# A change to a kernel

A Trainium2 kernel in raw Bass. Each change is traced through the code before it is run; then its result is given, and at the end why.

## The inputs

The reference program's inputs, by name, type and shape:

~~~text
x: float32 [4, 512, 512]
ctx_1024: float32 [4, 512, 256]
L0_xattn_in_proj_w: float32 [512, 256]
L0_xattn_conv_w: float32 [512, 4]
L0_xattn_conv_b: float32 [512]
L0_xattn_x_proj_w: float32 [48, 512]
L0_xattn_dt_proj_w: float32 [512, 16]
L0_xattn_dt_proj_b: float32 [512]
L0_xattn_A_log: float32 [512, 16]
L0_xattn_D: float32 [512]
L0_ffn_norm_w: float32 [512]
L0_ffn_gate_w: float32 [32, 512]
L0_ffn_w13: float32 [32, 512, 512]
L0_ffn_w2: float32 [32, 256, 512]
L0_ffn_shared_gate_w: float32 [512, 256]
L0_ffn_shared_up_w: float32 [512, 256]
L0_ffn_shared_down_w: float32 [256, 512]
L1_xattn_in_proj_w: float32 [512, 256]
L1_xattn_conv_w: float32 [512, 1, 4]
L1_xattn_conv_b: float32 [512]
L1_xattn_x_proj_w: float32 [48, 512]
L1_xattn_dt_proj_w: float32 [512, 16]
L1_xattn_dt_proj_b: float32 [512]
L1_xattn_A_log: float32 [512, 16]
L1_xattn_D: float32 [512]
L1_ffn_Wg: float32 [512, 8]
L1_ffn_bg: float32 [8]
L1_ffn_Wgate: float32 [6, 512, 256]
L1_ffn_bgate: float32 [6, 256]
L1_ffn_Wup: float32 [6, 512, 256]
L1_ffn_bup: float32 [6, 256]
L1_ffn_Wdown: float32 [6, 256, 512]
L1_ffn_bdown: float32 [6, 512]
L1_ffn_Ws_up: float32 [512, 512]
L1_ffn_bs_up: float32 [512]
L1_ffn_Ws_down: float32 [512, 512]
L1_ffn_bs_down: float32 [512]
L2_xattn_Wq: float32 [128, 256]
L2_xattn_bq: float32 [128]
L2_xattn_Wk: float32 [128, 256]
L2_xattn_bk: float32 [128]
L2_ffn_router_w: float32 [64, 512]
L2_ffn_w_gate: float32 [64, 512, 192]
L2_ffn_w_up: float32 [64, 512, 192]
L2_ffn_w_down: float32 [64, 192, 512]
L3_xattn_Wq: float32 [512, 2048]
L3_xattn_Wk: float32 [256, 2048]
L3_xattn_Wv: float32 [256, 2048]
L3_xattn_Wo: float32 [2048, 512]
L3_xattn_gq: float32 [128]
L3_xattn_gk: float32 [128]
L3_ffn_weight1: bfloat16 [1408, 512]
L3_ffn_weight2: bfloat16 [1408, 512]
L3_ffn_weight3: bfloat16 [512, 1408]
~~~

## The kernel

This version passes the check below. Parts that the changes do not touch are left out, as marked.

~~~python
from contextlib import ExitStack
import concourse.bass as bass
from concourse import mybir
F32 = mybir.dt.float32
BF16 = mybir.dt.bfloat16
I32 = mybir.dt.int32
U32 = mybir.dt.uint32
ACT = mybir.ActivationFunctionType
ALU = mybir.AluOpType
AX = mybir.AxisListType
P = 128
B = 4
L = 512
D = 512
T = B * L
NT = T // P
LT = L // P
KD = D // P
DC = 256
KC = DC // P
NS = 16
DR = 16
LN_EPS = 1e-5
EXP_FLOOR = -87.33654
ds = bass.ds
# ... lines 26 to 31 left out
    def sb(self, name, shape, dt=F32):
        return self.ctx.enter_context(self.nc.sbuf_tensor(f"{self.name}_{name}", shape, dt))
    def ps(self, name, shape, dt=F32):
        return self.ctx.enter_context(self.nc.psum_tensor(f"{self.name}_{name}", shape, dt))
    def sem(self, name):
        s = self.ctx.enter_context(self.nc.semaphore(f"{self.name}_{name}"))
        self.sems.append(s)
        return s
# ... lines 40 to 51 left out
class Own:
    def __init__(self, eng, sem):
        self.eng, self.sem, self.base, self.n = eng, sem, 0, 0
    def turn(self, i, per):
        self.start, self.per = self.base + self.n, per
        self.base, self.n = self.start + i * per, 0
    def turns_over(self, count):
        assert self.n == self.per, (self.n, self.per)
        self.base, self.n = self.start + count * self.per, 0
    def step(self, ins):
        ins.then_inc(self.sem, 1)
        self.n += 1
    def settle(self):
        self.eng.wait_ge(self.sem, self.base + self.n + 1)
    def link(self, ins):
        self.step(ins)
        self.settle()
def take_wait(eng, sem):
    eng.sem_inc(sem, 1)
def channels_first(ap):
    return ap.rearrange("(k p) n -> p k n", p=P)
def layer_norm(nc, g, name, zT=None, rms_weight=None, z_dram=None, router=None, keep_stats=None):
    with Stage(nc, name) as st:
# ... lines 75 to 82 left out
        own_dve = st.sem("own_dve")
        own_act = st.sem("own_act")
# ... lines 85 to 96 left out
        with st.block() as block:
            @block.sync
            def _(sp):
                if rms:
                    sp.dma_start(w_sb[:], rms_weight.rearrange("(a n) -> a n", a=1).broadcast_to([P, D])).then_inc(consts_in, 16)
# ... lines 102 to 157 left out
            def _(act):
                act.wait_ge(own_dve, 3)
                act.wait_ge(var_ready, 2)
                act.activation(std[:], mv[:, :, 1], ACT.Sqrt, bias=eps[:, 0:1]).then_inc(std_ready, 1)
                if rms:
                    act.wait_ge(var_ready, 3)
                    act.wait_ge(std_ready, 2)
                    act.activation(std2[:], std2[:], ACT.Sqrt, bias=eps[:, 1:2]).then_inc(std_ready, 1)
                if zT is None:
                    return
                with act.Fori(0, NT // 2) as i:
                    for s in range(2):
                        act.wait_ge(turned[s], i + 2)
                        if router:
                            router.wait_for_reader(act, i, s)
                            act.activation(zTs[:, s, :], psT[:, s, :], ACT.Copy).then_inc(router.zTs_ready, 1)
                        act.activation(zT[:, :, ds((i * 2 + s) * P, P)],
                                       psT[:, s, :].rearrange("p (k n) -> p k n", k=KD), ACT.Copy).then_inc(taken[s], 1)
# ... lines 176 to 178 left out
            def _(pe):
                if zT is None:
                    return
                with pe.Fori(0, NT // 2) as i:
                    for s in range(2):
                        pe.wait_ge(z_ready, i * 2 + s + 2)
                        pe.wait_ge(taken[s], i + 1)
                        for k in range(KD):
                            last = pe.transpose(psT[:, s, k * P:(k + 1) * P], z[:, s, k * P:(k + 1) * P], g.ident[:])
# ... lines 188 to 194 left out
class Router:
# ... lines 196 to 221 left out
        self.before = st.sb("before", [P, E])
# ... lines 223 to 241 left out
    def prepare(self, dve, own):
        dve.wait_ge(self.iotas, 4)
        own.step(dve.tensor_copy(self.iota[:], self.iota_i[:]))
        own.step(dve.tensor_copy(self.tok[:], self.row_i[:]))
        own.step(dve.tensor_copy(self.dump[:], self.dump_i[:]))
# ... lines 247 to 261 left out
    def exponentials(self, act, i, s):
        act.wait_ge(self.clamped, i * 2 + s + 2)
        act.activation(self.e_all[:, s, :], self.logits[:, s, :], ACT.Exp,
                       accum_out=self.z_sum[:, s:s + 1]).then_inc(self.exps_done, 1)
        act.activation(self.e_best[:, s, :], self.best[:, s, :], ACT.Exp).then_inc(self.exps_done, 1)
    def choose(self, dve, own, i, s):
# ... lines 268 to 272 left out
        take_wait(dve, self.tick)
        own.link(dve.max(top, lg))
        own.link(dve.tensor_scalar(lg, lg, top[:, 0:1], EXP_FLOOR, ALU.subtract, ALU.max))
        take_wait(dve, self.tick)
        dve.max(top, lg).then_inc(self.clamped, 1)
        dve.wait_ge(self.clamped, n + 2)
        take_wait(dve, self.tick)
        own.link(dve.max_index(self.which[:, s, :], top, lg))
        own.link(dve.tensor_copy(self.small[:, s, 0, :], self.which[:, s, :]))
        own.link(dve.tensor_tensor(self.onehot[:, s, :, :], self.iota[:].unsqueeze(1).broadcast_to([P, K, E]),
                                   v(0).unsqueeze(2).broadcast_to([P, K, E]), ALU.is_equal))
        dve.tensor_reduce(self.mask[:, s, :], self.onehot[:, s, :, :].rearrange("p k e -> p e k"), AX.X, ALU.add).then_inc(self.mask_ready, 1)
        dve.wait_ge(self.mask_ready, n + 2)
        dve.wait_ge(self.counted, n + 2)
        own.step(dve.tensor_tensor(self.before[:], self.before[:], self.mask[:, s, :], ALU.add))
        own.link(dve.tensor_tensor(self.masked[:, s, :, :], self.onehot[:, s, :, :],
                                   self.psC[:, s, 0:E].unsqueeze(1).broadcast_to([P, K, E]), ALU.mult))
        own.link(dve.tensor_reduce(v(1), self.masked[:, s, :, :], AX.X, ALU.add))
        own.step(dve.tensor_scalar(v(2), v(1), float(C - 1), None, ALU.min))
        own.step(dve.tensor_scalar(v(3), v(1), float(C), None, ALU.is_ge))
        own.link(dve.scalar_tensor_tensor(v(4), v(0), float(C), v(1), ALU.mult, ALU.add))
        own.step(dve.scalar_tensor_tensor(g.slot_of[:, ds(n, 1), 0:K].rearrange("p a k -> p (a k)"), v(0), float(C), v(2), ALU.mult, ALU.add))
        own.link(dve.tensor_tensor(v(5), self.dump[:, s, :], v(4), ALU.subtract))
        own.link(dve.tensor_tensor(v(5), v(5), v(3), ALU.mult))
        dve.wait_ge(self.slots_used, i * 2 + 1)
        own.step(dve.tensor_copy(self.tok_i[:, s:s + 1], self.tok[:]))
        own.link(dve.tensor_tensor(self.slot_i[:, s, :], v(4), v(5), ALU.add))
        dve.tensor_scalar(self.tok[:], self.tok[:], float(P), None, ALU.add).then_inc(self.slots_ready, 1)
        dve.wait_ge(self.exps_done, 2 * n + 2 + 1)
        own.link(dve.reciprocal(self.small[:, s, 6, 0:1], self.z_sum[:, s:s + 1]))
        own.link(dve.tensor_scalar(v(5), self.e_best[:, s, 0:K], self.small[:, s, 6, 0:1], None, ALU.mult))
        own.link(dve.tensor_reduce(self.small[:, s, 6, 1:2], v(5), AX.X, ALU.add))
        own.link(dve.tensor_scalar(self.small[:, s, 6, 1:2], self.small[:, s, 6, 1:2], self.eps, None, ALU.add))
        own.link(dve.reciprocal(self.small[:, s, 6, 2:3], self.small[:, s, 6, 1:2]))
        own.link(dve.tensor_scalar(v(5), v(5), self.small[:, s, 6, 2:3], None, ALU.mult))
        w = g.weight_of[:, ds(n, 1), 0:K].rearrange("p a k -> p (a k)")
        if self.keep_overflow:
            own.step(dve.tensor_copy(w, v(5)))
        else:
            own.link(dve.tensor_scalar(v(3), v(3), -1.0, 1.0, ALU.mult, ALU.add))
            own.step(dve.tensor_tensor(w, v(5), v(3), ALU.mult))
    def scatter(self, pool):
        g, E, K, C = self.g, self.E, self.K, self.C
        pool.iota(self.iota_i[:], [[1, E]], base=0, channel_multiplier=0).then_inc(self.iotas, 1)
        pool.iota(self.row_i[:], [[0, 1]], base=0, channel_multiplier=1).then_inc(self.iotas, 1)
        pool.iota(self.dump_i[:], [[P, 2 * K]], base=E * C, channel_multiplier=1).then_inc(self.iotas, 1)
        table = g.slot_token[0:E * C + 2 * K * P]
        pool.dma_start(table.rearrange("(p n) a -> p (n a)", p=P), g.zeros_i[:, 0:E * C // P + 2 * K]).then_inc(self.table_zeroed, 16)
        pool.wait_ge(self.table_zeroed, 16)
        with pool.Fori(0, NT // 2) as i:
            for s in range(2):
                pool.wait_ge(self.slots_ready, i * 2 + s + 2)
                take_wait(pool, self.pool_tick)
                for k in range(K):
                    pool.indirect_dma_start(table, bass.IndirectOffsetOnAxis(ap=self.slot_i[:, s, k:k + 1], axis=0),
                                            self.tok_i[:, s:s + 1], None).then_inc(self.scattered[s], 16)
                pool.wait_ge(self.scattered[s], 16 * K * (i + 1))
# ... lines 330 to 362 stand in the diff
        convolved = st.sem("convolved")
        u_ready = st.sem("u_ready")
# ... lines 365 to 544 stand in the diff
                    for j in range(4):
                        pool.wait_ge(scanned[j % 2], i * 2 + j // 2 + 2)
                        pool.tensor_tensor(h[:, j, :, :], h[:, j, :, :], bc[:, j, 1, :].unsqueeze(1).broadcast_to([P, ET, L]),
                                           ALU.mult).then_inc(weighted[j], 1)
def experts_wide(nc, g, name, E, C, F, w13, w2):
    CT, FT = C // P, F // P
    with Stage(nc, name) as st:
        idx = st.sb("idx", [P, 2, CT], I32)
        wa = st.sb("wa", [P, 2, KD, 2 * F])
        wb = st.sb("wb", [P, 2, FT, D])
        xg = st.sb("xg", [P, 2, CT, D])
        xgT = st.sb("xgT", [P, 2, KD, C])
        act_g = st.sb("act_g", [P, 2, C])
        hT = st.sb("hT", [P, FT, C])
        out = st.sb("out", [P, 2, CT, D])
        psT = st.ps("psT", [P, 2, C])
        psG = st.ps("psG", [P, 2 * FT, C])
        psO = st.ps("psO", [P, 2, D])
        own_act = st.sem("own_act")
        idx_in = st.sems_of("idx_in", 2)
        w_in = st.sems_of("w_in", 2)
        gathered = [g.pool_sem(f"{name}_gathered{i}") for i in range(2)]
        pool_tick = st.sem("pool_tick")
        turned = st.sem("turned")
        xgT_ready = st.sem("xgT_ready")
        gated = st.sem("gated")
# ... lines 571 to 577 left out
        with st.block() as block:
            @block.sync
            def _(sp):
                def load(e, s):
                    sp.dma_start(idx[:, s, :], table[:, ds(e, 1), :].rearrange("p a j -> p (a j)")).then_inc(idx_in[s], 16)
                    sp.dma_start(wa[:, s, :, :], w13[ds(e, 1), :, :].rearrange("e (k p) n -> p (e k) n", p=P)).then_inc(w_in[s], 16)
                    sp.dma_start(wb[:, s, :, :], w2[ds(e, 1), :, :].rearrange("e (k p) n -> p (e k) n", p=P)).then_inc(w_in[s], 16)
                def store(e, s, done):
                    sp.wait_ge(out_ready, done * CT + 1)
# ... lines 587 to 600 left out
            def _(pool):
                with pool.Fori(0, E // 2) as i:
                    for s in range(2):
                        pool.wait_ge(idx_in[s], i * 16 + 16 + 1)
                        pool.wait_ge(turned, i * 8 + 1)
                        take_wait(pool, pool_tick)
# ... lines 607 to 609 left out
            def turns(eng, first, body):
                first(0, 0)
                with eng.Fori(0, E // 2 - 1) as i:
# ... lines 613 to 617 left out
            def _(pe):
                def turn(e, s):
                    pe.wait_ge(gathered[s], (e + 2 - s) * 8 * CT)
                    for k in range(KD):
                        pe.wait_ge(xgT_ready, e * KD + (k if k else 1))
                        for j in range(CT):
                            last = pe.transpose(psT[:, k % 2, j * P:(j + 1) * P], xg[:, s, j, k * P:(k + 1) * P], g.ident[:])
                        last.then_inc(turned, 1)
                def body(e, s, more):
                    pe.wait_ge(w_in[s], (e + 2 - s) * 16 + 1)
# ... lines 628 to 636 left out
                    if more:
                        turn(e + 1, 1 - s)
# ... lines 639 to 645 left out
                turns(pe, turn, body)
            @block.scalar
            def _(act):
                def take(e, s):
                    for k in range(KD):
                        act.wait_ge(turned, e * KD + k + 2)
                        act.activation(xgT[:, s, k, :], psT[:, k % 2, :], ACT.Copy).then_inc(xgT_ready, 1)
                def body(e, s, more):
                    for f in range(FT):
                        act.wait_ge(gated, e * 2 * FT + 2 * f + 2)
                        act.wait_ge(h_ready, e * FT + 1)
                        act.activation(act_g[:, f, :], psG[:, f, :], ACT.Silu).then_inc(silu_done, 1)
                    if more:
# ... lines 659 to 661 left out
            def _(dve):
                def body(e, s, more):
# ... lines 664 to 673 left out
class Gather:
# ... lines 675 to 682 left out
    def rows_of_tiles(self, pool):
        K, idx = self.K, self.idx
        with pool.Fori(0, NT // 2) as i:
            for s in range(2):
# ... lines 687 to 689 left out
                take_wait(pool, self.pool_tick)
# ... lines 691 to 703 left out
def combine(nc, g, name, slots, K):
    with Stage(nc, name) as st:
        gather = Gather(g, st, K, slots)
        own_dve = st.sem("own_dve")
# ... lines 708 to 720 left out
def experts_narrow(nc, g, name, E, C, F, w_gate, w_up, w_down):
    FH, R = F // 2, 4
    with Stage(nc, name) as st:
# ... lines 724 to 737 left out
        w_in = st.sems_of("w_in", R)
# ... lines 739 to 764 left out
        with st.block() as block:
            @block.sync
            def _(sp):
                def load(i, s):
                    e = i * R + s
                    sp.dma_start(idx[:, s, :], table[:, ds(e, 1), :].rearrange("p e a -> p (e a)")).then_inc(idx_in[s], 16)
                    sp.dma_start(wa[:, s, :, 0:F], w_gate[ds(e, 1), :, :].rearrange("e (k p) n -> p (e k) n", p=P)).then_inc(w_in[s], 16)
                    sp.dma_start(wa[:, s, :, F:2 * F], w_up[ds(e, 1), :, :].rearrange("e (k p) n -> p (e k) n", p=P)).then_inc(w_in[s], 16)
                    sp.dma_start(wb[:, s, :, :], w_down[ds(e, 1), :, :].rearrange("e (k p) n -> p (e k) n", p=FH)).then_inc(w_in[s], 16)
# ... lines 774 to 790 left out
            def _(pool):
                def body(i, s):
# ... lines 793 to 795 left out
                    take_wait(pool, pool_tick)
# ... lines 797 to 800 left out
            def _(pe):
# ... lines 802 to 817 left out
                def body(i, s):
                    e = i * R + s
                    pe.wait_ge(w_in[s], i * 48 + 48 + 1)
# ... lines 821 to 839 left out
            def _(act):
                def take_rows(i, s):
# ... lines 842 to 845 left out
                    act.activation(xgT[:, s % 2, :, :].rearrange("p k n -> p (k n)"), psT[:, s % 2, :], ACT.Copy).then_inc(xgT_ready, 1)
                def body(i, s):
# ... lines 848 to 850 left out
                    act.activation(act_g[:], psG[:, s % 2, 0:F], ACT.Silu).then_inc(silu_done, 1)
# ... lines 852 to 874 left out
def combine_and_shared_expert(nc, g, name, slots, K, zT, F, w_gate, w_up, w_down):
    FT, G = F // P, 512
    GT = G // P
    with Stage(nc, name) as st:
# ... lines 879 to 887 left out
        own_dve = st.sem("own_dve")
        w_in = st.sem("w_in")
# ... lines 890 to 893 left out
        added = st.sem("added")
        with st.block() as block:
            @block.sync
            def _(sp):
                for dst, src in ((wg, w_gate), (wu, w_up), (wd, w_down)):
                    sp.dma_start(dst[:], channels_first(src)).then_inc(w_in, 16)
# ... lines 900 to 903 left out
            def _(pe):
                pe.wait_ge(w_in, 49)
                with pe.Fori(0, T // G) as i:
# ... lines 907 to 914 left out
                    for j in range(GT):
                        pe.wait_ge(added, (i * GT + j - 1 if j else i * GT) + 1)
# ... lines 917 to 921 left out
            def _(act):
                with act.Fori(0, T // G) as i:
                    for f in range(FT):
                        act.wait_ge(gated, i * 2 * FT + 2 * f + 2)
                        act.wait_ge(h_ready, i * FT + 1)
                        act.activation(act_g[:, f, :], psG[:, 0, f, :], ACT.Silu).then_inc(silu_done, 1)
            @block.vector
            def _(dve):
                own = Own(dve, own_dve)
                with dve.Fori(0, T // G) as i:
# ... lines 932 to 943 left out
                    for j in range(GT):
                        dve.wait_ge(down, i * GT + j + 2)
                        x_tile = g.x[:, ds(i * GT + j, 1), :].rearrange("p a n -> p (a n)")
                        dve.tensor_tensor(x_tile, x_tile, psO[:, j % 2, :], ALU.add).then_inc(added, 1)
                own.turns_over(T // G)
class SoftRouter:
    def __init__(self, g, E, n, gateT, bias):
        self.g, self.E, self.n, self.gateT, self.bias = g, E, n, gateT, bias
# ... lines 952 to 955 left out
        self.bias_sb = st.sb("bias", [P, E])
# ... lines 957 to 975 left out
    def load(self, sp):
        sp.dma_start(self.wg[:], self.gateT).then_inc(self.router_in, 16)
        sp.dma_start(self.bias_sb[:], self.bias.rearrange("(a n) -> a n", a=1).broadcast_to([P, self.E])).then_inc(self.router_in, 16)
# ... lines 979 to 994 left out
    def exponentials(self, act, i, s):
        act.wait_ge(self.clamped, i * 2 + s + 2)
        act.activation(self.e_all[:, s, :], self.logits[:, s, :], ACT.Exp).then_inc(self.exps_done, 1)
    def choose(self, dve, own, i, s):
# ... lines 999 to 1002 left out
        take_wait(dve, self.tick)
        own.link(dve.max(top, lg))
        take_wait(dve, self.tick)
# ... lines 1006 to 1010 left out
        dve.tensor_scalar(lg, lg, top[:, 0:1], None, ALU.subtract).then_inc(self.clamped, 1)
# ... lines 1012 to 1019 left out
    def scatter(self, pool):
        pool.iota(self.iota_i[:], [[1, self.E]], base=0, channel_multiplier=0).then_inc(self.iotas, 1)
def soft_experts(nc, g, name, zT, N, F, w_gate, b_gate, w_up, b_up, w_down, b_down, s_up, sb_up, s_down, sb_down, nf4):
    FT, G, ST = F // P, 512, 512 // P
    GT, NG = G // P, T // G
    with Stage(nc, name) as st:
        wa = st.sb("wa", [P, 2, KD, 2 * F])
        wd = st.sb("wd", [P, 2, FT, D])
        cols = st.sb("cols", [P, 2, N, FT])
# ... lines 1029 to 1039 left out
        w_in = st.sems_of("w_in", 2)
# ... lines 1041 to 1045 left out
        own_dve = st.sem("own_dve")
# ... lines 1047 to 1051 left out
        with st.block() as block:
            @block.sync
            def _(sp):
                for dst, src in ((ws[:], channels_first(s_up)), (cols_s[:], sb_up), (cols[:, 0, :, :], b_gate), (cols[:, 1, :, :], b_up),
                                 (wsd[:], channels_first(s_down)), (bs[:], sb_down.rearrange("(a n) -> a n", a=1).broadcast_to([P, D])),
                                 (bd[:].rearrange("p n d -> p (n d)"), b_down.rearrange("(a n) d -> a (n d)", a=1).broadcast_to([P, N * D]))):
                    sp.dma_start(dst, src).then_inc(consts_in, 16)
                def load(e, s):
                    for dst, src, k in ((wa[:, s, :, 0:F], w_gate, P), (wa[:, s, :, F:2 * F], w_up, P), (wd[:, s, :, :], w_down, P)):
                        sp.dma_start(dst, src[ds(e, 1), :, :].rearrange("e (k p) n -> p (e k) n", p=P)).then_inc(w_in[s], 16)
# ... lines 1062 to 1068 left out
            def _(pe):
# ... lines 1070 to 1085 left out
                with pe.Fori(0, N // 2) as e2:
                    for s in range(2):
                        with pe.Fori(0, NG) as i:
                            pe.wait_ge(w_in[s], e2 * 48 + 48 + 1)
# ... lines 1090 to 1107 left out
            def _(act):
                act.wait_ge(consts_in, 113)
                with act.Fori(0, NG) as i:
                    for f in range(ST):
                        act.wait_ge(s_gated, i * ST + f + 2)
                        act.wait_ge(s_down_done, i * GT + 1)
                        act.activation(hT[:, f, :], psG[:, f, :], ACT.Silu, bias=cols_s[:, f:f + 1]).then_inc(s_h, 1)
                with act.Fori(0, N) as e:
                    with act.Fori(0, NG) as i:
                        u = e * NG + i
                        for f in range(FT):
                            act.wait_ge(gated, u * 2 * FT + 2 * f + 2)
                            act.wait_ge(h_ready, u * FT + 1)
                            act.activation(act_g[:, f, :], psG[:, f, :], ACT.Silu,
                                           bias=cols[:, 0, ds(e, 1), f:f + 1].rearrange("p a b -> p (a b)")).then_inc(silu_done, 1)
            @block.vector
            def _(dve):
                own = Own(dve, own_dve)
                dve.wait_ge(consts_in, 113)
                with dve.Fori(0, NT // 2) as i:
                    own.turn(i, 2)
                    for s in range(2):
# ... lines 1130 to 1132 left out
                        dve.tensor_tensor(x_tile, x_tile, tmp[:, s, :], ALU.add).then_inc(s_taken, 1)
# ... lines 1134 to 1162 left out
def feature_attention(nc, g, name, zT, wqT, bq, wkT, bk):
    MT = L // P
    with Stage(nc, name) as st:
        ctxT = st.sb("ctxT", [P, KC, T])
        wq = st.sb("wq", [P, KC, P])
        wk = st.sb("wk", [P, KC, P])
        bias = st.sb("bias", [P, 2])
# ... lines 1170 to 1179 left out
        w_in = st.sem("w_in")
        projected = st.sem("projected")
# ... lines 1182 to 1191 left out
        added = st.sem("added")
# ... lines 1193 to 1261 left out
def cross_attention(nc, g, name, zT, wq, wk, wv, wo, gq, gk):
    H, J = 16, L // P
    SCALE = P ** -0.5
    with Stage(nc, name) as st:
        ctxT = st.sb("ctxT", [P, KC, T])
# ... lines 1267 to 1288 left out
        w_in = st.sem("w_in")
        own_dve = st.sem("own_dve")
        own_act = st.sem("own_act")
        head_in = st.sems_of("head_in", 2)
        projected = st.sem("projected")
        squared = st.sem("squared")
        copied = st.sem("copied")
        summed = st.sem("summed")
# ... lines 1297 to 1308 left out
        y_done = st.sem("y_done")
        added = st.sem("added")
# ... lines 1311 to 1504 left out
class Nf4:
    N, BL, PARTS = 5632, 64, 8
# ... lines 1507 to 1512 left out
    def allocate(self, st):
        N, BL, NB, GP = self.N, self.BL, self.NB, self.GP
        self.w = st.sb("nf4_w", [P, N], BF16)
        self.step = st.sb("nf4_step", [P, N // 2], BF16)
# ... lines 1517 to 1587 left out
    def scale(self, dve, own, n):
# ... lines 1589 to 1613 left out
    def find_codes(self, dve, own, n, half, first):
        cut = slice(half * self.N // 2, (half + 1) * self.N // 2)
        scaled, value, above, step = self.w[:, cut], self.value[:, cut], self.above[:], self.step[:]
# ... lines 1617 to 1634 left out
def turn_weights(nc, g, name, values, groups):
    NW, _, N = values.shape
    R = N // (4 * P)
    with Stage(nc, name) as st:
# ... lines 1639 to 1643 left out
        with st.block() as block:
# ... lines 1645 to 1659 left out
            def copy_out(eng, parity, copy):
                for i in range(parity, NW * R, 2):
                    eng.wait_ge(turned, i + 2)
                    dst = groups[i // R](v[:, i // R, :], i % R)[1]
# ... lines 1664 to 1670 left out
def nf4_feed_forward(nc, g, name, zT, w1T, w2T, w3T, F):
    FT, G = F // P, 512
    GT = G // P
    with Stage(nc, name) as st:
# ... lines 1675 to 1682 left out
        added = st.sem("added")
# ... lines 1684 to 1724 left out
        def sb(name, shape, dt=F32):
            return ctx.enter_context(nc.sbuf_tensor(name, shape, dt))
# ... lines 1727 to 1730 left out
        g.ident, g.ones, g.earlier = (sb(n, [P, P]) for n in ("ident", "ones", "earlier"))
# ... lines 1732 to 1738 left out
        g.ctxT = a["ctxT"]
# ... lines 1740 to 1821 left out
def laid_out(inputs):
# ... lines 1823 to 1827 left out
    for n in ("L0_xattn", "L1_xattn"):
        cols = [a[f"{n}_conv_w"].reshape(D, 4), a[f"{n}_conv_b"][:, None], a[f"{n}_dt_proj_b"][:, None],
# ... lines 1830 to 1872 left out
~~~

## The check

Each version is built for the chip and then run in the instruction-level simulator with its race detector on. The run must end, and the outputs must be finite and agree with the reference within bounds. A version can fail by a data race, a semaphore race, a deadlock, NaN or inf, wrong values, a read of memory that it has not written, or a refusal by the build. The simulator fills memory that was never written with NaN and refuses most reads of bytes that still belong to an earlier tile.

## Change 1, to the kernel above

~~~diff
--- before.py
+++ after.py
@@ -330,33 +330,34 @@
                 pool.sem_inc(self.slots_used, 1)
 def mixer(nc, g, name, w):
     ET = D // P
+    HT = ET // 2
     with Stage(nc, name) as st:
-        ctxT = st.sb("ctxT", [P, KC, T])
+        ctxT = st.sb("ctxT", [P, KC, L])
         w_in = st.sb("w_in", [P, KC, D])
         w_x = st.sb("w_x", [P, ET, DR + 2 * NS])
         w_dt = st.sb("w_dt", [DR, D])
         cols = st.sb("cols", [P, ET, 7 + NS])
         A = st.sb("A", [P, ET, NS])
-        diagD = st.sb("diagD", [P, ET, P])
+        diag = st.sb("diag", [P, 5, ET, P])
         xpad = st.sb("xpad", [P, ET, L + 3])
         u = st.sb("u", [P, ET, L])
         delta = st.sb("delta", [P, ET, L])
+        delta_next = st.sb("delta_next", [P, ET, L])
         du = st.sb("du", [P, ET, L])
         gate = st.sb("gate", [P, ET, L])
         x_dbl = st.sb("x_dbl", [DR + 2 * NS, L])
+        relu = st.sb("relu", [P, HT, L])
+        soft = st.sb("soft", [P, HT, L])
+        tail = st.sb("tail", [P, HT, L])
         decay = st.sb("decay", [P, 2, ET, L])
         h = st.sb("h", [P, 4, ET, L])
         bc = st.sb("bc", [P, 4, 2, L])
-        conv, soft = h[:, 0, :, :], h[:, 1, :, :]
-        tail, relu = h[:, 2, :, :], h[:, 3, :, :]
-        yT = h[:, 0, :, :]
         psY = st.ps("psY", [P, ET, L])
         psA = st.ps("psA", [P, 4, L])
         bc_rows = nc.dram_tensor(f"{name}_bc_rows", (B, NS, 2, L), F32).ap()
         weights_in = st.sem("weights_in")
+        ctx_in = st.sem("ctx_in")
         own_dve = st.sem("own_dve")
-        own_act = st.sem("own_act")
-        own_pool = st.sem("own_pool")
         a_exp = st.sem("a_exp")
         projected = st.sem("projected")
         padded = st.sem("padded")
@@ -365,180 +366,258 @@
         dbl_done = st.sem("dbl_done")
         dbl_copied = st.sem("dbl_copied")
         step_done = st.sem("step_done")
-        logs_ready = st.sem("logs_ready")
-        relu_ready = st.sem("relu_ready")
-        abs_done = st.sem("abs_done")
+        act_soft = st.sem("act_soft")
+        dve_soft = st.sem("dve_soft")
         exp_done = st.sem("exp_done")
         plus_one = st.sem("plus_one")
+        logs_ready = st.sem("logs_ready")
         delta_ready = st.sem("delta_ready")
+        delta_copied = st.sem("delta_copied")
+        du_ready = st.sem("du_ready")
         rows_stored = st.sem("rows_stored")
         bc_in = st.sems_of("bc_in", 4)
+        sp_tick = st.sem("sp_tick")
+        driven = st.sem("driven")
         decayed = st.sem("decayed")
         scanned = st.sems_of("scanned", 2)
         weighted = st.sems_of("weighted", 4)
         summed = st.sems_of("summed", 4)
-        y_done = st.sem("y_done")
         gate_ready = st.sem("gate_ready")
         y_gated = st.sem("y_gated")
         y_turned = st.sem("y_turned")
         added = st.sem("added")
         flat = lambda ap: ap.rearrange("p e n -> p (e n)")
+        def sequences(eng, main):
+            main(0, True, True)
+            with eng.Fori(1, B - 1) as b:
+                main(b, False, True)
+            main(B - 1, False, False)
         with st.block() as block:
             @block.sync
             def _(sp):
-                for dst, src in ((ctxT[:], g.ctxT), (w_in[:], w["in_projT"]), (w_x[:], w["x_projT"]),
-                                 (w_dt[:], w["dt_projT"]), (cols[:], w["cols"])):
+                for dst, src in ((w_in[:], w["in_projT"]), (w_x[:], w["x_projT"]), (w_dt[:], w["dt_projT"]), (cols[:], w["cols"])):
                     sp.dma_start(dst, src).then_inc(weights_in, 16)
-                with sp.Fori(0, B) as b:
+                def load_context(b):
+                    sp.dma_start(ctxT[:], g.ctxT[:, :, ds(b * L, L)]).then_inc(ctx_in, 16)
+                def store_rows(b):
                     sp.wait_ge(dbl_copied, b + 2)
+                    take_wait(sp, sp_tick)
                     for half in range(2):
                         sp.dma_start(bc_rows[ds(b, 1), :, half, :].rearrange("b n l -> (b n) l"),
                                      x_dbl[DR + half * NS:DR + (half + 1) * NS, :]).then_inc(rows_stored, 16)
-                    with sp.Fori(0, NS // 4) as i:
-                        for j in range(4):
-                            sp.wait_ge(rows_stored, 32 * b + 32 + 1)
-                            sp.wait_ge(weighted[j], b * 4 + i + 1)
-                            sp.dma_start(bc[:, j, :, :].rearrange("p a l -> p (a l)"),
-                                         bc_rows[ds(b, 1), ds(i * 4 + j, 1), :, :].rearrange("b n a l -> (b n) (a l)")
-                                         .broadcast_to([P, 2 * L])).then_inc(bc_in[j], 16)
+                def main(b, first, more):
+                    if more:
+                        sp.wait_ge(projected, b * ET + ET + 1)
+                        take_wait(sp, sp_tick)
+                        load_context(b + 1)
+                    sp.wait_ge(rows_stored, 32 * b + 32 + 1)
+                    take_wait(sp, sp_tick)
+                    for n in range(NS):
+                        sp.wait_ge(weighted[n % 4], b * 4 + n // 4 + 1)
+                        take_wait(sp, sp_tick)
+                        sp.dma_start(bc[:, n % 4, :, :].rearrange("p a l -> p (a l)"),
+                                     bc_rows[ds(b, 1), n:n + 1, :, :].rearrange("b n a l -> (b n) (a l)")
+                                     .broadcast_to([P, 2 * L])).then_inc(bc_in[n % 4], 16)
+                        if n == 15 and more:
+                            store_rows(b + 1)
+                load_context(0)
+                store_rows(0)
+                sequences(sp, main)
             @block.tensor
             def _(pe):
-                pe.wait_ge(weights_in, 81)
-                pe.wait_ge(own_dve, 1 + ET + 1)
-                with pe.Fori(0, B) as b:
-                    pe.wait_ge(added, b * LT + 1)
-                    for et in range(ET):
+                def project(b, ets):
+                    for et in ets:
                         for k in range(KC):
-                            last = pe.matmul(psA[:, et, :], w_in[:, k, et * P:(et + 1) * P],
-                                             ctxT[:, k, ds(b * L, L)], start=(k == 0), stop=(k == KC - 1))
+                            last = pe.matmul(psA[:, et, :], w_in[:, k, et * P:(et + 1) * P], ctxT[:, k, :],
+                                             start=(k == 0), stop=(k == KC - 1))
                         last.then_inc(projected, 1)
+                def convolve(b, et):
+                    pe.wait_ge(padded, b * ET + et + 2)
+                    for tap in range(4):
+                        last = pe.matmul(psA[:, et, :], diag[:, tap, et, :], xpad[:, et, tap:tap + L], start=(tap == 0), stop=(tap == 3))
+                    last.then_inc(convolved, 1)
+                def project_steps(b):
                     for et in range(ET):
                         pe.wait_ge(u_ready, b * ET + et + 2)
-                        last = pe.matmul(psA[0:DR + 2 * NS, 0, :], w_x[:, et, :], u[:, et, :],
-                                         start=(et == 0), stop=(et == ET - 1))
+                        last = pe.matmul(psA[0:DR + 2 * NS, 0, :], w_x[:, et, :], u[:, et, :], start=(et == 0), stop=(et == ET - 1))
                     last.then_inc(dbl_done, 1)
-                    for et in range(ET):
-                        pe.matmul(psY[:, et, :], diagD[:, et, :], u[:, et, :], start=True, stop=False,
-                                  skip_group_check=True)
+                def widen_steps(b):
                     pe.wait_ge(dbl_copied, b + 2)
                     for et in range(ET):
-                        last = pe.matmul(psA[:, et, :], w_dt[:, et * P:(et + 1) * P], x_dbl[0:DR, :], start=True, stop=True)
-                        last.then_inc(step_done, 1)
-                    with pe.Fori(0, NS // 4 - 1) as i:
-                        for j in range(4):
-                            pe.wait_ge(weighted[j], b * 4 + i + 2)
-                            for et in range(ET):
-                                last = pe.matmul(psY[:, et, :], g.ident[:], h[:, j, et, :], start=False, stop=False,
-                                                 skip_group_check=True)
-                            last.then_inc(summed[j], 1)
-                    for j in range(4):
-                        pe.wait_ge(weighted[j], b * 4 + 4 + 1)
-                        for et in range(ET):
-                            last = pe.matmul(psY[:, et, :], g.ident[:], h[:, j, et, :], start=False, stop=(j == 3),
-                                             skip_group_check=True)
-                        last.then_inc(summed[j], 1)
+                        pe.matmul(psA[:, et, :], w_dt[:, et * P:(et + 1) * P], x_dbl[0:DR, :], start=True, stop=True).then_inc(step_done, 1)
+                def turn_output(b):
                     pe.wait_ge(y_gated, b + 2)
                     for lt in range(LT):
                         for et in range(ET):
-                            last = pe.transpose(psA[:, lt, et * P:(et + 1) * P], yT[:, et, lt * P:(lt + 1) * P], g.ident[:])
+                            last = pe.transpose(psA[:, lt, et * P:(et + 1) * P], gate[:, et, lt * P:(lt + 1) * P], g.ident[:])
                         last.then_inc(y_turned, 1)
+                def main(b, first, more):
+                    if not first:
+                        turn_output(b - 1)
+                    for et in range(ET):
+                        pe.matmul(psY[:, et, :], diag[:, 4, et, :], u[:, et, :], start=True, stop=False, skip_group_check=True)
+                    for n in range(NS):
+                        pe.wait_ge(weighted[n % 4], b * 4 + n // 4 + 2)
+                        for et in range(ET):
+                            last = pe.matmul(psY[:, et, :], g.ident[:], h[:, n % 4, et, :], start=False, stop=(n == NS - 1),
+                                             skip_group_check=True)
+                        last.then_inc(summed[n % 4], 1)
+                        if more:
+                            if n == 1:
+                                pe.wait_ge(ctx_in, 16 * b + 32 + 1)
+                                pe.wait_ge(added, b * LT + 1)
+                                project(b + 1, (0, 1))
+                            elif n == 2:
+                                project(b + 1, (2, 3))
+                            elif 3 <= n < 7:
+                                convolve(b + 1, n - 3)
+                            elif n == 7:
+                                project_steps(b + 1)
+                            elif n == 9:
+                                widen_steps(b + 1)
+                pe.wait_ge(weights_in, 65)
+                pe.wait_ge(ctx_in, 17)
+                project(0, range(ET))
+                pe.wait_ge(own_dve, 5 * ET + 2)
+                for et in range(ET):
+                    convolve(0, et)
+                project_steps(0)
+                widen_steps(0)
+                sequences(pe, main)
+                turn_output(B - 1)
             @block.scalar
             def _(act):
-                act.wait_ge(weights_in, 81)
-                act.activation(A[:], cols[:, :, 7:7 + NS], ACT.Exp).then_inc(a_exp, 1)
-                act.wait_ge(own_dve, 2 + ET + 1)
-                own = Own(act, own_act)
-                with act.Fori(0, B) as b:
-                    own.turn(b, 1)
-                    for et in range(ET):
+                def pad(b, ets):
+                    for et in ets:
                         act.wait_ge(projected, b * ET + et + 2)
                         act.activation(xpad[:, et, 3:3 + L], psA[:, et, :], ACT.Copy).then_inc(padded, 1)
+                def silus(b):
+                    act.wait_ge(du_ready, b + 1)
                     for et in range(ET):
                         act.wait_ge(convolved, b * ET + et + 2)
-                        act.activation(u[:, et, :], conv[:, et, :], ACT.Silu, bias=cols[:, et, 4:5]).then_inc(u_ready, 1)
+                        act.activation(u[:, et, :], psA[:, et, :], ACT.Silu, bias=cols[:, et, 4:5]).then_inc(u_ready, 1)
+                def gates(b):
+                    act.wait_ge(y_turned, b * LT + 1)
                     for et in range(ET):
                         last = act.activation(gate[:, et, :], g.x[:, ds(b * ET + et, 1), :].rearrange("p a n -> p (a n)"), ACT.Silu,
                                               bias=g.shift[:, ds(b * ET + et, 1)], scale=g.rstd[:, ds(b * ET + et, 1)])
                     last.then_inc(gate_ready, 1)
+                def copy_steps(b):
                     act.wait_ge(dbl_done, b + 2)
+                    act.wait_ge(rows_stored, 32 * b + 1)
                     act.activation(x_dbl[:], psA[0:DR + 2 * NS, 0, :], ACT.Copy).then_inc(dbl_copied, 1)
-                    for et in range(ET):
+                def exponential(b, r):
+                    ets = range(r * HT, (r + 1) * HT)
+                    log = flat(delta_next[:, r * HT:(r + 1) * HT, :])
+                    act.wait_ge(delta_ready, b * 2 + r + 1)
+                    for et in ets:
                         act.wait_ge(step_done, b * ET + et + 2)
-                        last = act.activation(relu[:, et, :], psA[:, et, :], ACT.Identity, bias=cols[:, et, 5:6])
-                    own.link(last)
-                    act.activation(flat(delta[:]), flat(relu), ACT.Abs).then_inc(abs_done, 1)
-                    act.wait_ge(abs_done, b + 2)
-                    act.activation(flat(soft), flat(delta[:]), ACT.Exp, scale=-1.0).then_inc(exp_done, 1)
-                    act.wait_ge(plus_one, b + 2)
-                    act.activation(flat(delta[:]), flat(tail), ACT.Ln).then_inc(logs_ready, 1)
-                    act.wait_ge(delta_ready, b + 2)
-                    with act.Fori(0, NS // 2) as i:
-                        for s in range(2):
-                            act.wait_ge(scanned[s], b * (NS // 2) + i + 1)
-                            for et in range(ET):
-                                last = act.activation(decay[:, s, et, :], delta[:, et, :], ACT.Exp,
-                                                      scale=A[:, et, ds(i * 2 + s, 1)])
-                            last.then_inc(decayed, 1)
-                own.turns_over(B)
+                        act.activation(relu[:, et - r * HT, :], psA[:, et, :], ACT.Relu, bias=cols[:, et, 5:6])
+                        last = act.activation(delta_next[:, et, :], psA[:, et, :], ACT.Abs, bias=cols[:, et, 5:6])
+                    last.then_inc(act_soft, 1)
+                    act.wait_ge(act_soft, b * 2 + r + 2)
+                    act.activation(flat(soft[:]), log, ACT.Exp, scale=-1.0).then_inc(exp_done, 1)
+                def logarithm(b, r):
+                    log = flat(delta_next[:, r * HT:(r + 1) * HT, :])
+                    act.wait_ge(plus_one, b * 2 + r + 2)
+                    act.activation(log, flat(tail[:]), ACT.Ln).then_inc(logs_ready, 1)
+                def main(b, first, more):
+                    act.wait_ge(delta_ready, b * 2 + 3)
+                    act.activation(flat(delta[:]), flat(delta_next[:]), ACT.Copy).then_inc(delta_copied, 1)
+                    act.wait_ge(delta_copied, b + 2)
+                    for n in range(NS):
+                        act.wait_ge(scanned[n % 2], b * (NS // 2) + n // 2 + 1)
+                        for et in range(ET):
+                            last = act.activation(decay[:, n % 2, et, :], delta[:, et, :], ACT.Exp, scale=A[:, et, n:n + 1])
+                        last.then_inc(decayed, 1)
+                        if more and n == 5:
+                            pad(b + 1, (0, 1))
+                        if more and n == 6:
+                            pad(b + 1, (2, 3))
+                        if n == 9:
+                            if more:
+                                silus(b + 1)
+                            gates(b)
+                            act.preload_act_table_set("natural_log_exp_and_others")
+                        if more and n == 11:
+                            copy_steps(b + 1)
+                        if more and n in (12, 14):
+                            exponential(b + 1, (n - 12) // 2)
+                        if more and n in (13, 15):
+                            logarithm(b + 1, (n - 12) // 2)
+                act.wait_ge(weights_in, 65)
+                act.activation(A[:], cols[:, :, 7:7 + NS], ACT.Exp).then_inc(a_exp, 1)
+                act.wait_ge(own_dve, 5 * ET + 3)
+                pad(0, range(ET))
+                silus(0)
+                copy_steps(0)
+                act.preload_act_table_set("natural_log_exp_and_others")
+                for r in range(2):
+                    exponential(0, r)
+                    logarithm(0, r)
+                sequences(act, main)
             @block.vector
             def _(dve):
-                own = Own(dve, own_dve)
-                own.step(dve.memset(xpad[:, :, 0:3], 0.0))
-                dve.wait_ge(weights_in, 81)
-                for et in range(ET):
-                    own.step(dve.tensor_scalar(diagD[:, et, :], g.ident[:], cols[:, et, 6:7], None, ALU.mult))
-                dve.wait_ge(a_exp, 2)
-                own.link(dve.tensor_scalar(A[:], A[:], -1.0, None, ALU.mult))
-                with dve.Fori(0, B) as b:
-                    own.turn(b, 3 * ET + 4 + NS)
-                    for et in range(ET):
-                        dve.wait_ge(padded, b * ET + et + 2)
-                        own.link(dve.tensor_scalar(conv[:, et, :], xpad[:, et, 0:L], cols[:, et, 0:1], None, ALU.mult))
-                        for tap in range(1, 4):
-                            out = dve.scalar_tensor_tensor(conv[:, et, :], xpad[:, et, tap:tap + L], cols[:, et, tap:tap + 1],
-                                                           conv[:, et, :], ALU.mult, ALU.add)
-                            if tap < 3:
-                                own.link(out)
-                            else:
-                                out.then_inc(convolved, 1)
-                    dve.wait_ge(abs_done, b + 2)
-                    dve.tensor_scalar(flat(relu), flat(relu), 0.0, None, ALU.max).then_inc(relu_ready, 1)
-                    dve.wait_ge(exp_done, b + 2)
-                    dve.tensor_scalar(flat(tail), flat(soft), 1.0, None, ALU.add).then_inc(plus_one, 1)
-                    dve.wait_ge(logs_ready, b + 2)
-                    own.link(dve.scalar_tensor_tensor(flat(delta[:]), flat(tail), 1.0, flat(delta[:]), ALU.is_gt, ALU.mult))
-                    own.link(dve.scalar_tensor_tensor(flat(tail), flat(tail), -1.0, flat(soft), ALU.add, ALU.subtract))
-                    dve.wait_ge(relu_ready, b + 2)
-                    own.link(dve.tensor_tensor(flat(tail), flat(relu), flat(tail), ALU.subtract))
-                    dve.tensor_tensor(flat(delta[:]), flat(delta[:]), flat(tail), ALU.add).then_inc(delta_ready, 1)
-                    dve.wait_ge(delta_ready, b + 2)
-                    own.step(dve.tensor_tensor(flat(du[:]), flat(delta[:]), flat(u[:]), ALU.mult))
-                    inner = own.n
-                    with dve.Fori(0, NS // 4) as i:
-                        for j in range(4):
-                            n = i * 4 + j
-                            if j == 0:
-                                dve.wait_ge(own_dve, own.base + inner + 1)
-                            dve.wait_ge(bc_in[j], (b * 4 + i) * 16 + 16 + 1)
-                            dve.wait_ge(summed[j], b * 4 + i + 1)
-                            dve.tensor_tensor(h[:, j, :, :], du[:], bc[:, j, 0, :].unsqueeze(1).broadcast_to([P, ET, L]),
-                                              ALU.mult).then_inc(own_dve, 1)
-                            dve.wait_ge(own_dve, own.base + inner + n + 2)
-                            dve.wait_ge(decayed, b * NS + n + 2)
-                            for et in range(ET):
-                                last = dve.tensor_tensor_scan(h[:, j, et, :], decay[:, j % 2, et, :], h[:, j, et, :], 0.0,
-                                                              ALU.mult, ALU.add)
-                            last.then_inc(scanned[j % 2], 1)
-                    own.n += NS
+                def one_plus(b, r):
+                    dve.wait_ge(exp_done, b * 2 + r + 2)
+                    dve.tensor_scalar(flat(tail[:]), flat(soft[:]), 1.0, None, ALU.add).then_inc(plus_one, 1)
+                def softplus(b, r):
+                    log = flat(delta_next[:, r * HT:(r + 1) * HT, :])
+                    done = b * 6 + r * 3
+                    dve.wait_ge(logs_ready, b * 2 + r + 2)
+                    dve.scalar_tensor_tensor(log, flat(tail[:]), 1.0, log, ALU.is_gt, ALU.mult).then_inc(dve_soft, 1)
+                    dve.wait_ge(dve_soft, done + 2)
+                    dve.scalar_tensor_tensor(flat(tail[:]), flat(tail[:]), -1.0, flat(soft[:]), ALU.add, ALU.subtract).then_inc(dve_soft, 1)
+                    dve.wait_ge(dve_soft, done + 3)
+                    dve.tensor_tensor(flat(tail[:]), flat(relu[:]), flat(tail[:]), ALU.subtract).then_inc(dve_soft, 1)
+                    dve.wait_ge(dve_soft, done + 4)
+                    dve.tensor_tensor(log, log, flat(tail[:]), ALU.add).then_inc(delta_ready, 1)
+                def gate_output(b):
                     for j in range(4):
                         dve.wait_ge(summed[j], b * 4 + 4 + 1)
                     dve.wait_ge(gate_ready, b + 2)
-                    dve.tensor_tensor(flat(yT), flat(psY[:]), flat(gate[:]), ALU.mult).then_inc(y_gated, 1)
+                    dve.tensor_tensor(flat(gate[:]), flat(psY[:]), flat(gate[:]), ALU.mult).then_inc(y_gated, 1)
+                def add_output(b):
                     for lt in range(LT):
                         dve.wait_ge(y_turned, b * LT + lt + 2)
                         x_tile = g.x[:, ds(b * LT + lt, 1), :].rearrange("p a n -> p (a n)")
                         dve.tensor_tensor(x_tile, x_tile, psA[:, lt, :], ALU.add).then_inc(added, 1)
-                own.turns_over(B)
+                def main(b, first, more):
+                    dve.wait_ge(delta_ready, b * 2 + 3)
+                    dve.tensor_tensor(flat(du[:]), flat(delta_next[:]), flat(u[:]), ALU.mult).then_inc(du_ready, 1)
+                    dve.wait_ge(du_ready, b + 2)
+                    for n in range(NS):
+                        j = n % 4
+                        dve.wait_ge(bc_in[j], (b * 4 + n // 4) * 16 + 16 + 1)
+                        dve.wait_ge(summed[j], b * 4 + n // 4 + 1)
+                        dve.tensor_tensor(h[:, j, :, :], du[:], bc[:, j, 0, :].unsqueeze(1).broadcast_to([P, ET, L]),
+                                          ALU.mult).then_inc(driven, 1)
+                        dve.wait_ge(driven, b * NS + n + 2)
+                        dve.wait_ge(decayed, b * NS + n + 2)
+                        for et in range(ET):
+                            last = dve.tensor_tensor_scan(h[:, j, et, :], decay[:, n % 2, et, :], h[:, j, et, :], 0.0, ALU.mult, ALU.add)
+                        last.then_inc(scanned[n % 2], 1)
+                        if not first and n == 1:
+                            gate_output(b - 1)
+                        if not first and n == 2:
+                            add_output(b - 1)
+                        if more and n in (12, 14):
+                            one_plus(b + 1, (n - 12) // 2)
+                        if more and n in (13, 15):
+                            softplus(b + 1, (n - 12) // 2)
+                dve.memset(xpad[:, :, 0:3], 0.0).then_inc(own_dve, 1)
+                dve.wait_ge(weights_in, 65)
+                for tap, col in enumerate((0, 1, 2, 3, 6)):
+                    for et in range(ET):
+                        dve.tensor_scalar(diag[:, tap, et, :], g.ident[:], cols[:, et, col:col + 1], None, ALU.mult).then_inc(own_dve, 1)
+                dve.wait_ge(a_exp, 2)
+                dve.tensor_scalar(A[:], A[:], -1.0, None, ALU.mult).then_inc(own_dve, 1)
+                for r in range(2):
+                    one_plus(0, r)
+                    softplus(0, r)
+                sequences(dve, main)
+                gate_output(B - 1)
+                add_output(B - 1)
             @block.gpsimd
             def _(pool):
                 with pool.Fori(0, B * NS // 4) as i:
~~~

### Trace

**Step 1. Hunks.**
- Allocation: `ctxT` shrinks to one sequence. `diagD` becomes `diag` with five diagonals. `delta_next`, `relu`, `soft` and `tail` become separate tensors. The aliases over `h` go.
- Semaphores: new `ctx_in`, `act_soft`, `dve_soft`, `delta_copied`, `du_ready`, `sp_tick`, `driven`. `own_act`, `own_pool`, `relu_ready`, `abs_done`, `y_done` go.
- `sequences` peels b=0 and b=3 and loops b=1,2.
- SP: context loads per sequence; `store_rows(b+1)` at n=15.
- PE: convolution through `diag`; projection, convolution and step matmuls of b+1 inside the scan of b, all in the four `psA` banks.
- ACT: `xpad`, `u`, gate, step copy and softplus pieces interleaved with decays.
- DVE: softplus halves at n=12..15; output of b-1 at n=1,2.

**Step 2. Space and constants.** Bytes per partition, new: `ctxT` 4096, `w_in` 4096, `w_x` 768, `w_dt` 2048, `cols` 368, `A` 256, `diag` 10240, `xpad` 8240, five [4,512] tensors 40960, `x_dbl` 2048, three halves 12288, `decay` 16384, `h` 32768, `bc` 16384: 150944. The old stage was 134560, so growth is 16384. The outer total cannot be formed from the printed lines. `psY` and `psA` still fill eight banks.

Waits start one above the increments: `weights_in, 65` is four loads of 16 plus 1. `own_dve`: memset 1, diagonals 20, negated `A` 1. PE's `5 * ET + 2` = 22 covers 21 increments; ACT's 23 covers all 22. Both agree.

**Step 3. Context buffer.** Can `load_context(b + 1)` overwrite a `ctxT` still read? SP waits `projected >= b*4+5`: at b=0, 5, all four projections of sequence 0. PE waits `16*b+32+1`: 33 at b=0, 65 at b=2. Each load is issued only after the previous one was consumed, so no two share an increment window.

**Step 4. First use of `psA`.** Project(0) writes banks 0..3, and pad(0) reads each after `projected`. `convolve(0, et)` waits `padded >= et+2` and overwrites only the bank already read. `project_steps` writes bank 0 after `u_ready` for et=0, when the Silu has finished with bank 0; ACT may then read bank 1. `widen_steps` waits `dbl_copied`, and its other banks were released by the four `u_ready` waits. No two engines meet in a bank.

**Step 5. `psA` and `psY` in a middle trip, b=1.** PE begins with `turn_output(0)`, waiting `y_gated >= 2`. DVE raises it at n=1 of main(1), after `delta_ready >= 5`, so exponential(1) has finished reading `psA`. The same wait orders the DVE read of `psY` before the `diag[:, 4]` matmuls with `start=True`. `add_output(0)` reads bank lt after `y_turned >= lt+2`, while PE writes the next bank. Project(2) waits `added >= 5`, four additions. Does PE at n=1 block DVE at n=2? DVE n=2 needs `summed[2] >= 5`, already met, and decay 2, which needs scan 0. No cycle.

**Step 6. Interleaving within one scan.** Question: can the blocking waits close a cycle? pad for banks 0,1 follows ACT n=5, which needs scan 3, which needs the earlier group's `summed[3]`. pad for banks 2,3 follows n=6, needing scan 4 and hence PE n=0.

PE n=7 blocks on `u_ready`. ACT's silus come at n=9, needing scan 7, which needs `summed[3]` of PE n=3; they also need the convolutions at PE n=3..6. PE n=9 blocks on `dbl_copied`. ACT n=11 needs scan 9, hence PE n=5, and `dbl_done` from PE n=7. DVE n=12 needs PE n=8, which follows `project_steps`. Each awaited event lies behind the waiter, since `summed[n % 4]` is raised before the extra work in its turn.

**Step 7. Softplus pipeline.** ACT n=12 runs exponential(b+1,0) after its decay 12; DVE n=12 runs `one_plus` after scan 12. ACT n=13 logs after `plus_one`, DVE n=13 finishes, and exponential(b+1,1) at n=14 waits `delta_ready >= (b+1)*2+2`, the first half of b+1. So `relu`, `soft` and `tail` are rewritten only after DVE has read them.

Counts: `dve_soft` adds three per half, `done = b*6 + r*3`; for b=1,r=1 `done` is 9 and waits are 11, 12, 13. Right. `act_soft` rises only on the last Abs. The PSUM page calls the ScalarE queue strict FIFO, and the printed order puts every earlier Relu and Abs before it; Exp waits for that increment.

The arithmetic is ln(1+s) masked by `is_gt`, plus relu minus ((1+s)-1-s), as before.

**Step 8. `delta_next`, `u` and `du`.** Could exponential(b+1) overwrite `delta_next` before DVE multiplies it into `du`? `silus(b+1)` waits `du_ready >= b+2` earlier on ACT, and ACT's own copy is awaited through `delta_copied`. The same `du_ready` protects `u` from Silu, while PE's `diag[:, 4]` read of `u` precedes, in PE order, the convolutions whose `convolved` Silu awaits. `du` is rewritten after DVE awaited `driven` for n=15. All these orders hold.

**Step 9. `h`, `bc`, `decay`.** At b=1, n=4: `bc_in[0] >= 97`, six loads (four in b=0, two in b=1); `summed[0] >= 6`, five sums; `driven >= 22`; `decayed >= 22`. ACT's decay 4 waits `scanned[0] >= 11`, ten even scans, the last being n=2. At the end, b=3, n=15: `bc_in[3] >= 257`, sixteen loads. GpSimd's printed loop waits scan counts two per group, matching parity n % 2. SP reloads `bc` after `weighted`, which itself follows DVE's read.

**Step 10. Rows in DRAM.** `copy_steps(b+1)` waits `rows_stored >= 32*(b+1)+1`, both stores of b, before rewriting `x_dbl`; PE's read of it precedes `dbl_done`. `store_rows(b+1)` follows the bc loads of b and targets another row. Main(b+1) waits `32*(b+1)+33` before reading it.

**Step 11. Gate and tail.** gates(b) waits `y_turned >= b*4+1`, all transposes of b-1, before rewriting `gate`. DVE multiplies in place, one PSUM input, exactly aligned. `g.x` rows of b are read by gates(b) before `add_output(b)`, ordered by `gate_ready`. At b=3 gates still runs, and `turn_output(3)` and the closing DVE pair finish the sequence.

**Step 12. Operands.** Relu, Abs, Exp, Ln and Copy: the ScalarE page says cheap functions fill every set and that `natural_log_exp_and_others` holds exp and ln. Whether the builder offers `preload_act_table_set` is not printed. The diagonal matmuls put 512 fp32 in one bank with `start` on tap 0 only. The taps read `xpad` columns up to 3+511, within 515, and columns 0:3 come from the memset awaited in `own_dve`.

**Step 13. Weighing.** No fault was found. The riskiest new access is the overlapped writing of `delta_next` and `u` for b+1, closed by `act.wait_ge(du_ready, b + 1)` as called with b+1. The residue is the unseen outer space total and the preload call. The forecast is that the version passes.

Verdict before the run: it passes the check (chance of passing: 83 in 100).

### Result

The version passed the check.

## Why change 1 passed

A near version deadlocked:

~~~text
DeadlockException: Deadlock detected!
simulate(): machine quiescent with 39 timeline(s) still parked — deadlock:
  core 0 I-1156: parked on SemWait { wait: SyncWait { sync_type: semaphore, id: 128, ant_name: Some("m0_plus_one"), wait_mode: sem_ge_imm, wait_value: Some(4), wait_reg: None }, receive_overhead_ns: 8 }
  core 0 I-13016: parked on SemWait { wait: SyncWait { sync_type: semaphore, id: 145, ant_name: Some("m0_weighted3"), wait_mode: sem_ge_reg, wait_value: None, wait_reg: Some("SP_tmp_340") }, receive_overhead_ns: 0 }
[cut]
~~~

From that version to this one (the hunks that bear on the fault; 5 others are left out):

~~~diff
--- before.py
+++ after.py
@@ -502,5 +507,5 @@
                     act.wait_ge(rows_stored, 32 * b + 1)
                     act.activation(x_dbl[:], psA[0:DR + 2 * NS, 0, :], ACT.Copy).then_inc(dbl_copied, 1)
-                def softplus(b, r):
+                def exponential(b, r):
                     ets = range(r * HT, (r + 1) * HT)
                     log = flat(delta_next[:, r * HT:(r + 1) * HT, :])
@@ -513,4 +518,6 @@
                     act.wait_ge(act_soft, b * 2 + r + 2)
                     act.activation(flat(soft[:]), log, ACT.Exp, scale=-1.0).then_inc(exp_done, 1)
+                def logarithm(b, r):
+                    log = flat(delta_next[:, r * HT:(r + 1) * HT, :])
                     act.wait_ge(plus_one, b * 2 + r + 2)
                     act.activation(log, flat(tail[:]), ACT.Ln).then_inc(logs_ready, 1)
@@ -528,15 +535,15 @@
                         if more and n == 6:
                             pad(b + 1, (2, 3))
-                        if n == 10:
+                        if n == 9:
                             if more:
                                 silus(b + 1)
                             gates(b)
                             act.preload_act_table_set("natural_log_exp_and_others")
-                        if more and n == 12:
+                        if more and n == 11:
                             copy_steps(b + 1)
-                        if more and n == 14:
-                            softplus(b + 1, 0)
-                        if more and n == 15:
-                            softplus(b + 1, 1)
+                        if more and n in (12, 14):
+                            exponential(b + 1, (n - 12) // 2)
+                        if more and n in (13, 15):
+                            logarithm(b + 1, (n - 12) // 2)
                 act.wait_ge(weights_in, 65)
                 act.activation(A[:], cols[:, :, 7:7 + NS], ACT.Exp).then_inc(a_exp, 1)
@@ -546,14 +553,16 @@
                 copy_steps(0)
                 act.preload_act_table_set("natural_log_exp_and_others")
-                softplus(0, 0)
-                softplus(0, 1)
+                for r in range(2):
+                    exponential(0, r)
+                    logarithm(0, r)
                 sequences(act, main)
             @block.vector
             def _(dve):
+                def one_plus(b, r):
+                    dve.wait_ge(exp_done, b * 2 + r + 2)
+                    dve.tensor_scalar(flat(tail[:]), flat(soft[:]), 1.0, None, ALU.add).then_inc(plus_one, 1)
                 def softplus(b, r):
                     log = flat(delta_next[:, r * HT:(r + 1) * HT, :])
                     done = b * 6 + r * 3
-                    dve.wait_ge(exp_done, b * 2 + r + 2)
-                    dve.tensor_scalar(flat(tail[:]), flat(soft[:]), 1.0, None, ALU.add).then_inc(plus_one, 1)
                     dve.wait_ge(logs_ready, b * 2 + r + 2)
                     dve.scalar_tensor_tensor(log, flat(tail[:]), 1.0, log, ALU.is_gt, ALU.mult).then_inc(dve_soft, 1)
@@ -593,7 +602,8 @@
                         if not first and n == 2:
                             add_output(b - 1)
-                    if more:
-                        softplus(b + 1, 0)
-                        softplus(b + 1, 1)
+                        if more and n in (12, 14):
+                            one_plus(b + 1, (n - 12) // 2)
+                        if more and n in (13, 15):
+                            softplus(b + 1, (n - 12) // 2)
                 dve.memset(xpad[:, :, 0:3], 0.0).then_inc(own_dve, 1)
                 dve.wait_ge(weights_in, 65)
~~~

The riskiest place is the softplus of sequence b+1 inside the scan of b, where ACT and DVE wait on each other in turn. After decay 12, ACT issues `exponential`; DVE runs `one_plus` after scan 12. ACT issues decay 13 before `logarithm` waits on `plus_one`, and DVE's `softplus` follows scan 13. The pair repeats at n=14 and 15, so ACT never blocks ahead of a decay that DVE needs first.

In the near version ACT's whole softplus of the first half, including the `plus_one` wait, stood at n=14 (that of the second half at n=15), while DVE's stood after its n loop. DVE's scan 15 needed decay 15, which ACT issues only after n=14. I-1156 fits: `m0_plus_one` with wait value 4 is b*2+r+2 for sequence 1, first half, so the cycle closes in main(0).

I-13016 on `m0_weighted3` is likely a consequence: SP, already in trip b=1, waiting for the weighting of n=15. The message does not print DVE's wait, so that side is read from the code. `one_plus` at n=12 and 14 and `softplus` at n=13 and 15, both inside DVE's loop, prevent the cycle. The rule comes from the code: each in-order queue must issue what its partner needs before it waits for that partner.

On a chip. No chip run of this version is shown, and a pass in the simulator leaves that open.

The trace in hindsight. Step 7 decided it: "ACT n=12 runs exponential(b+1,0) after its decay 12; DVE n=12 runs `one_plus` after scan 12". It does not spell out that decay 13 and decay 15 are issued before `logarithm` blocks, and step 6's cycle search ended at n=12, so the near version's cycle was passed narrowly. Step 13 named the `du_ready` guard as the greatest risk, a different place. Recounted and right: 150944 bytes, 22 and 23 for `own_dve`, `done` 9 with waits 11, 12, 13, `bc_in` 97 and 257. Steps 2 and 12 left open the outer space total and the `preload_act_table_set` call, which rest on lines not printed; the pass settles both for the build.

To carry over. When one engine's chain is spread over another's loop turns, check for each blocking wait that every item the partner needs before answering it is issued earlier on the waiting queue.
